# A change to a kernel

A Trainium2 kernel in raw Bass. Each change is traced through the code before it is run; then its result is given, and at the end why.

## The inputs

From the reference program:

~~~python
kernel_name = 'mk_decoder_preln_d2_seqx_r4_8cc0c0'
~~~

The reference program's inputs, by name, type and shape:

~~~text
x: float32 [8, 512, 256]
ctx_1024: float32 [8, 1024, 256]
L0_attn_A: float32 [64, 64]
L0_attn_dt_A: float32 []
L0_attn_B_w: float32 [64, 256]
L0_attn_B_b: float32 [64]
L0_attn_C_w: float32 [64, 256]
L0_attn_C_b: float32 [64]
L0_attn_D_w: float32 [256, 64]
L0_attn_D_b: float32 [256]
L0_attn_conv_w: float32 [256, 1, 3]
L0_attn_conv_b: float32 [256]
L0_attn_gate_w: float32 [512, 256]
L0_attn_gate_b: float32 [512]
L0_attn_ln_in_g: float32 [256]
L0_attn_ln_in_b: float32 [256]
L0_attn_ln_st_g: float32 [64]
L0_attn_ln_st_b: float32 [64]
L0_xattn_wq: float32 [256, 256]
L0_xattn_bq: float32 [256]
L0_xattn_wk: float32 [256, 256]
L0_xattn_bk: float32 [256]
L0_xattn_wv: float32 [256, 256]
L0_xattn_bv: float32 [256]
L0_xattn_wo: float32 [256, 256]
L0_xattn_bo: float32 [256]
L0_ffn_qweights: int32 [6, 256, 256]
L0_ffn_scales: float32 [6, 256, 16]
L0_ffn_biases: float32 [6, 256]
L0_ffn_lora_a: float32 [6, 32, 256]
L0_ffn_lora_b: float32 [6, 256, 32]
L0_ffn_ln_gamma: float32 [3, 256]
L0_ffn_ln_beta: float32 [3, 256]
L1_attn_qkv_w: float32 [768, 256]
L1_attn_qkv_b: float32 [768]
L1_attn_fc_w: float32 [256, 256]
L1_attn_fc_b: float32 [256]
L1_xattn_g1: float32 [256]
L1_xattn_b1: float32 [256]
L1_xattn_g2: float32 [256]
L1_xattn_b2: float32 [256]
L1_xattn_Wq: float32 [256, 1024]
L1_xattn_Wkv: float32 [256, 2048]
L1_xattn_Wout: float32 [1024, 256]
L1_ffn_w_gate: float32 [1024, 256]
L1_ffn_w_up: float32 [1024, 256]
L1_ffn_w_down: float32 [256, 1024]
~~~

## The kernel

This version passes the check below. Parts that the changes do not touch are left out, as marked.

~~~python
from contextlib import ExitStack
import concourse.bass as bass
from concourse import mybir
F32 = mybir.dt.float32
F32R = mybir.dt.float32r
BF16 = mybir.dt.bfloat16
I32 = mybir.dt.int32
ALU = mybir.AluOpType
ACT = mybir.ActivationFunctionType
AX = mybir.AxisListType
P = 128
B, T, D = 8, 512, 256
TC = 1024
NT = T // P
KD = D // P
S = 64
# ... lines 17 to 22 left out
DH = 16
# ... lines 24 to 31 left out
XD = 64
# ... lines 33 to 36 left out
CT = TC // P
class Pools:
    def __init__(self, nc, ctx, tag):
        self.nc, self.ctx, self.tag = nc, ctx, tag
    def sb(self, name, shape, dt=F32):
        return self.ctx.enter_context(self.nc.sbuf_tensor(f"{self.tag}_{name}", shape, dt))
    def ps(self, name, shape, dt=F32):
        return self.ctx.enter_context(self.nc.psum_tensor(f"{self.tag}_{name}", shape, dt))
def sems(nc, ctx, tag, names):
    made = [nc.alloc_semaphore(f"{tag}_{n}") for n in names.split()]
    ctx.extend(made)
    return made
class NormBuffers:
    def __init__(self, nc, ctx, semctx, tag, tiles=NT):
# ... lines 51 to 53 left out
        self.mv = pool.sb("mv", [P, tiles, 2])
        self.turn = pool.sb("turn", [P, 1])
        self.var_eps = pool.sb("var_eps", [P, tiles])
        self.rstd = pool.sb("rstd", [P, tiles])
        (self.stats_done, self.mv_done, self.eps_added, self.rstd_done, self.normed) = sems(
            nc, semctx, tag + "_ln", "stats_done mv_done eps_added rstd_done normed")
# ... lines 60 to 70 left out
    def apply(self, dve, n, src, dst):
        dve.wait_ge(self.rstd_done, n + 1)
        for j in range(self.tiles):
            dve.tensor_scalar(dst(j), src(j), self.mv[:, j, 0:1], self.rstd[:, j:j + 1],
                              ALU.subtract, ALU.mult).then_inc(self.normed, 1)
# ... lines 76 to 78 left out
    def on_gpsimd(self, pool, n, g):
        pool.wait_ge(self.mv_done, (n + 1) * self.tiles)
        pool.tensor_tensor(self.var_eps[:, :], self.mv[:, :, 1], g.eps[:, 0:self.tiles], ALU.add).then_inc(self.eps_added, 1)
        pool.wait_ge(self.eps_added, n + 1)
        pool.tensor_tensor(self.rstd[:, :], self.var_eps[:, :], g.neg_half[:, 0:self.tiles],
                           ALU.pow).then_inc(self.rstd_done, 1)
# ... lines 85 to 106 left out
        pool_ = Pools(nc, ctx, "cw")
# ... lines 108 to 131 left out
def ssm_inputs(nc, io, g, semctx):
    with ExitStack() as ctx:
        pool_ = Pools(nc, ctx, "si")
# ... lines 135 to 159 left out
        scaled = pool_.sb("scaled", [P, CT])
        shift = pool_.sb("shift", [P, CT])
        zeros = pool_.sb("zeros", [P, CT])
# ... lines 163 to 165 left out
        tp = pool_.ps("tp", [P, KD, T])
# ... lines 167 to 193 left out
        with nc.Block() as block:
# ... lines 195 to 365 left out
            def _(act):
                def norm_context(b):
                    act.wait_ge(shift_done, b + 1)
                    act.wait_ge(turned, 4 * b)
                    for j in range(CT):
                        act.activation(cn[:, j, :], raw[:, b % 2, j, :], ACT.Identity, bias=shift[:, j:j + 1],
                                       scale=cnorm.rstd[:, j:j + 1]).then_inc(cnorm.normed, 1)
                def pad(b):
# ... lines 374 to 376 left out
                    for c in range(KD):
                        act.activation(xpad[:, c, 1:T + 1], tp[:, c, :], ACT.Identity, bias=col("ln_in_b", c),
                                       scale=col("ln_in_g", c)).then_inc(xpad_done, 1)
                def keep_turned(b, r, c):
# ... lines 381 to 383 left out
                    act.activation(nf[:, r, c, :], t_ps[:, :], ACT.Identity, bias=col("xb1", c),
                                   scale=col("xg1", c)).then_inc(turn_kept, 1)
# ... lines 386 to 650 left out
def scan(nc, io, g, semctx):
    with ExitStack() as ctx:
        pool_ = Pools(nc, ctx, "sc")
# ... lines 654 to 681 left out
        cleared, u_ready, uT_ready, v_ready, sum_ready, sigma_ready, r_ready = sems(
# ... lines 683 to 944 left out
def ssm_outputs(nc, io, g, semctx):
    Y_STEPS = NT + 2
    with ExitStack() as ctx:
        pool_ = Pools(nc, ctx, "so")
# ... lines 949 to 962 left out
        cleared, w_loaded, sq_done, ms_done, eps_done, rs_done, y_step, yT_ready, yT_done, o_ready, o_added, o_gated = sems(
# ... lines 964 to 967 left out
        x_done = sems(nc, semctx, "so", "x_even x_odd")
        u_loaded = sems(nc, semctx, "so", " ".join(f"u_{n}" for n in range(B // 2)))
        with nc.Block() as block:
            @block.sync
            def _(sp):
                sp.wait_ge(cleared, 2)
# ... lines 974 to 997 left out
            def _(pe):
                pe.wait_ge(w_loaded, 32)
                xv = w.xv[:, :, :, T:2 * T]
                for b in range(B):
# ... lines 1002 to 1005 left out
                    for j in range(NT):
                        last = pe.transpose(yt_ps[:, j * P:(j + 1) * P], y[:, j, :], g.ident[:, :])
# ... lines 1008 to 1016 left out
            def _(act):
                for b in range(B):
# ... lines 1019 to 1022 left out
                    act.activation(y_t[:, :], yt_ps[:, :], ACT.Copy).then_inc(yT_done, 1)
                    values.keep(act, b, 2)
                    values.keep(act, b, 3)
                    if b == 0:
                        act.wait_ge(q_loaded, 16)
                        act.activation(q_high[:, :, :], q_raw[:, :, :], ACT.Copy).then_inc(q_high_done, 1)
            @block.gpsimd
            def _(pool):
# ... lines 1031 to 1035 left out
                def add(b, par, it, has_next):
# ... lines 1037 to 1041 left out
                    if 1 <= b <= KD:
                        pool.wait_ge(q_high_done, 1)
                        pool.tensor_tensor(q_low[:, b - 1, :], q_raw[:, b - 1, :], q_high[:, b - 1, :].bitcast(F32),
                                           ALU.subtract).then_inc(q_low_done, 1)
# ... lines 1046 to 1049 left out
            def _(dve):
                dve.memset(d_w[:, :], 0.0).then_inc(cleared, 1)
                dve.memset(y[:, :, :], 0.0).then_inc(cleared, 1)
                dve.wait_ge(cleared, 2)
                dve.wait_ge(w_loaded, 32)
                dve.tensor_scalar(vec64[:, 2, :], vec64[:, 2, :], S ** 0.5, None, ALU.mult).then_inc(cleared, 1)
                dve.wait_ge(cleared, 3)
                def normed_state(b, par, it):
                    us = u[:, b, :, :]
                    dve.wait_ge(u_loaded[b // 2], 16)
                    dve.tensor_tensor(sq[:, :, :], us, us, ALU.mult).then_inc(sq_done, 1)
                    dve.wait_ge(sq_done, b + 1)
                    dve.tensor_reduce(ms[:, :], sq[:, :, :], AX.X, ALU.add).then_inc(ms_done, 1)
                def times_c(b, par):
                    dve.wait_ge(rs_done, b + 1)
                    dve.wait_ge(yT_ready, b)
                    for j in range(NT):
                        dve.scalar_tensor_tensor(out=y[:, j, 0:S], in0=u[:, b, j, :], scalar=rs[:, j:j + 1],
                                                 in1=vec64[:, 2, :], op0=ALU.mult, op1=ALU.mult).then_inc(y_step, 1)
# ... lines 1069 to 1072 left out
                    dve.tensor_tensor(ys, ys, g.c[:, bass.ds(b * NT, NT), :], ALU.mult).then_inc(y_step, 1)
                def batch(b, par, it, has_next):
# ... lines 1075 to 1083 left out
                    dve.tensor_tensor(o[:, par, :, :], o[:, par, :, :], g.gate[:, bass.ds(b * NT, NT), :],
                                      ALU.mult).then_inc(o_gated, 1)
# ... lines 1086 to 1089 left out
def attention_inputs(nc, io, g, semctx, tag, own_keys, wq, wk, wv, bq, bk, qstack, kstack, vaug):
    KT = NT
    with ExitStack() as ctx:
        pool_ = Pools(nc, ctx, tag)
# ... lines 1094 to 1101 left out
        norm = NormBuffers(nc, ctx, semctx, tag)
        tp = pool_.ps("tp", [P, KD, T])
# ... lines 1104 to 1106 left out
        (w_loaded, ones_set, xT_ready, xT_done, q_ready, k_ready, v_ready, q_high, k_high, q_low, k_low, v_done, v_stored) = sems(
            nc, semctx, tag, "w_loaded ones_set xT_ready xT_done q_ready k_ready v_ready q_high k_high q_low k_low v_done v_stored")
        q_stored = sems(nc, semctx, tag, "q_stored_even q_stored_odd")
        k_stored = sems(nc, semctx, tag, "k_stored_even k_stored_odd")
# ... lines 1111 to 1116 left out
        with nc.Block() as block:
# ... lines 1118 to 1138 left out
            def _(pe):
                def turn(b):
                    pe.wait_ge(norm.normed, NT * b + NT)
                    for c in range(KD):
                        for j in range(NT):
                            last = pe.transpose(tp[:, c, j * P:(j + 1) * P], xn[:, j, c * P:(c + 1) * P], g.ident[:, :])
# ... lines 1145 to 1175 left out
            def _(act):
                def keep_turned(b):
                    act.wait_ge(xT_ready, b + 1)
                    for c in range(KD):
                        act.activation(xT[:, c, :], tp[:, c, :], ACT.Copy).then_inc(xT_done, 1)
                def batch(b, has_next):
# ... lines 1182 to 1184 left out
                    for m in range(KD):
                        act.activation(qparts[:, par, 0, m, :], q_ps[:, m, :], ACT.Identity, bias=g.col(bq, m)).then_inc(q_high, 1)
                    if own_keys:
                        act.wait_ge(k_ready, b + 1)
                        act.wait_ge(k_stored[par], 16 * STORES * (b // 2))
                        for m in range(KD):
                            act.activation(kparts[:, par, 0, m, :], k_ps[:, m, :], ACT.Identity, bias=g.col(bk, m)).then_inc(k_high, 1)
                        for r in range(VR):
                            act.wait_ge(v_ready, VR * b + r + 1)
                            act.wait_ge(v_stored, 16 * b)
                            for i in range(2):
                                act.activation(v1[:, :, 2 * r + i, :, 0:DH],
                                               v_ps[:, r % 2, i, :].rearrange("p (g h d) -> p g h d", g=GROUPS, h=GH),
                                               ACT.Copy).then_inc(v_done, 1)
# ... lines 1199 to 1204 left out
            def _(pool):
                pool.memset(v1[:, :, :, :, :], 1.0).then_inc(ones_set, 1)
                with pool.Fori(0, B) as b:
                    norm.on_gpsimd(pool, b, g)
            @block.vector
            def _(dve):
                def moments(b):
                    norm.moments(dve, b, lambda j: g.x[:, b * NT + j, :])
                def norm_batch(b):
                    norm.apply(dve, b, lambda j: g.x[:, b * NT + j, :], lambda j: xn[:, j, :])
                    if own_keys:
                        dve.wait_ge(norm.normed, NT * b + NT)
                        xb = g.x[:, bass.ds(b * NT, NT), :]
                        dve.tensor_tensor(xb, xb, xn[:, :, :], ALU.add)
                def low_part(b, m, full, bias, parts, high, low):
                    dve.wait_ge(high, KD * b + m + 1)
                    dve.scalar_tensor_tensor(out=parts[:, b % 2, 1, m, :], in0=full[:, m, :], scalar=g.col(bias, m),
                                             in1=parts[:, b % 2, 0, m, :].bitcast(F32), op0=ALU.add, op1=ALU.subtract).then_inc(low, 1)
# ... lines 1223 to 1248 left out
def attention(nc, io, g, semctx, tag, keys, qstack, kstack, vaug, wo, bo, bv, beside=None):
# ... lines 1250 to 1255 left out
    AHEAD = 6
    OUT, TURN, BACK = 0, 2, 3
    scale = DH ** -0.5
# ... lines 1259 to 1266 left out
    def pairs_of(unit, kt):
        first = MP * (unit + 1) + AHEAD + 2 * kt
# ... lines 1269 to 1273 left out
    m_turns.add("bias", 0)
    for j in range(MP + AHEAD):
# ... lines 1276 to 1292 left out
    with ExitStack() as ctx:
        pool_ = Pools(nc, ctx, tag)
# ... lines 1295 to 1308 left out
        bias = pool_.sb("bias", [P, D])
# ... lines 1310 to 1312 left out
        (w_loaded, ones_set, ones_loaded, cleared, m_ready, m_reduced, neg_done, neg_turned, shift_done, s_ready, p_done,
         pv_done, ot_done, turned, inv_done, on_done, back, on_t_done, bias_step, proj_ready, x_biased, x_done) = sems(
            nc, semctx, tag, "w_loaded ones_set ones_loaded cleared m_ready m_reduced neg_done neg_turned shift_done s_ready "
            "p_done pv_done ot_done turned inv_done on_done back on_t_done bias_step proj_ready x_biased x_done")
        loaded = sems(nc, semctx, tag, " ".join(f"loaded{u}" for u in range(GROUPS)))
        if beside:
            beside.semaphores(nc, semctx)
        with nc.Block() as block:
            @block.sync
            def _(sp):
# ... lines 1323 to 1333 left out
                def shift_rows(unit):
                    sp.wait_ge(neg_turned, unit + 1)
                    for i in range(2):
                        row = 64 * i + STACK
                        for r in range(2):
                            sp.dma_start(qs[row:row + 1, unit % GROUPS, r, :].rearrange("p (k q) -> p k q", k=NT).bitcast(F32),
                                         turned_neg[2 * i + r:P:32, :, :].rearrange("p x q -> p (x q)")).then_inc(shift_done, 16)
# ... lines 1341 to 1359 left out
            def _(pe):
# ... lines 1361 to 1367 left out
                def max_banks(kind, n):
# ... lines 1369 to 1375 left out
                    elif before == "bias":
# ... lines 1377 to 1401 left out
                def turn(unit):
                    pe.wait_ge(ot_done, unit + 1)
                    out = max_banks("turn", unit)
                    for qt in range(NT):
                        last = pe.transpose(out[:, 0, qt * P:(qt + 1) * P], ot[:, qt * P:(qt + 1) * P], g.ident[:, :])
                    last.then_inc(turned, 1)
                def turn_back(pair):
                    pe.wait_ge(on_done, 2 * pair + 2)
                    out = score_bank("back", pair)
                    for qt in range(NT):
                        last = pe.transpose(out[:, qt * P:(qt + 1) * P], on[:, qt, :], g.ident[:, :])
# ... lines 1413 to 1423 left out
                out = max_banks("bias", 0)
# ... lines 1425 to 1427 left out
                for j in range(MP + AHEAD):
                    max_pair(j)
                pe.wait_ge(ones_loaded, 32)
                for unit in range(UNITS):
                    u = unit % GROUPS
                    pe.wait_ge(shift_done, 64 * (unit + 1))
# ... lines 1434 to 1462 left out
            def _(act):
                def keep_output(unit):
                    act.wait_ge(pv_done, KT * (unit + 1))
                    act.wait_ge(turned, unit)
                    act.activation(ot[:, :], o_ps[:, :], ACT.Copy).then_inc(ot_done, 1)
                def keep_back(pair):
# ... lines 1469 to 1471 left out
                    act.activation(on_t[:, pair // KD % 2, pair % KD, :], s_ps[:, s_turns.bank("back", pair), :], ACT.Copy).then_inc(on_t_done, 1)
                def weight(unit, kt, h):
                    n = GH * (unit * KT + kt) + h
                    act.wait_ge(s_ready, n + 1)
                    act.activation(pr[:, 2 * (kt % 2) + h // 2, h % 2, :], s_ps[:, s_turns.bank("tile", n), :], ACT.Exp,
                                   scale=scale).then_inc(p_done, 1)
# ... lines 1478 to 1493 left out
            def _(pool):
                pool.memset(ones[:, :], 1.0).then_inc(ones_set, 1)
                pool.memset(neg[:, :, :], 0.0).then_inc(cleared, 1)
                pool.wait_ge(bias_step, KD + 2)
                for b in range(B):
                    xb = g.x[:, b * NT:(b + 1) * NT, :]
                    pool.tensor_tensor(xb, xb, bias[:, :].unsqueeze(1).broadcast_to([P, NT, D]), ALU.add).then_inc(x_biased, 1)
# ... lines 1501 to 1503 left out
            def _(dve):
# ... lines 1505 to 1512 left out
                def negate(unit):
# ... lines 1514 to 1517 left out
                    dve.wait_ge(shift_done, 64 * unit)
                    dve.transpose(turned_neg[:, :, :].rearrange("p x q -> p q x"), neg[:, :, :]).then_inc(neg_turned, 1)
                def normalise(unit):
# ... lines 1521 to 1527 left out
                    dve.tensor_tensor(on[:, :, half].rearrange("p q (h d) -> p q h d", h=GH), heads[:, :, :, 0:DH],
                                      inv[:, :, :].unsqueeze(3).broadcast_to([P, NT, GH, DH]), ALU.mult).then_inc(on_done, 1)
# ... lines 1530 to 1537 left out
                dve.tensor_tensor(bias[:, :], m_ps[:, m_turns.bank("bias", 0), 0, 0:D], g.row(bo), ALU.add).then_inc(bias_step, 1)
                dve.wait_ge(cleared, 1)
                for j in range(MP + AHEAD):
# ... lines 1541 to 1556 left out
FFN_BLOCKS = 3
# ... lines 1558 to 1560 left out
class LoraWeights:
    def __init__(self, nc, io, ctx):
        pool_ = Pools(nc, ctx, "fw")
# ... lines 1564 to 1568 left out
        pool_ = Pools(nc, ctx, "fq")
        self.q = pool_.sb("q", [P, 2 * FFN_BLOCKS, KD, D], I32)
        self.scl = pool_.sb("scl", [P, 2 * FFN_BLOCKS, KD, D])
    def semaphores(self, nc, semctx):
        self.loaded, self.scaled, self.dequant = sems(nc, semctx, "fw", "loaded scaled dequant")
# ... lines 1574 to 1582 left out
    def dequantise(self, pool):
        W = 2 * FFN_BLOCKS
        pool.wait_ge(self.loaded, 16 * (3 + W * KD))
        for i in range(W):
            pool.tensor_scalar(self.w[:, i, :, :], self.q[:, i, :, :], 1.0 / 7.5, -1.0, ALU.mult, ALU.add).then_inc(self.scaled, 1)
        for i in range(W):
            pool.wait_ge(self.scaled, W)
            pool.tensor_tensor(self.w[:, i, :, :], self.w[:, i, :, :], self.scl[:, i, :, :], ALU.mult).then_inc(self.dequant, 1)
        pool.wait_ge(self.dequant, W)
# ... lines 1592 to 1605 stand in the diff
        ht_lo = pool_.sb("ht_lo", [P, 2, KD, T], F32R)
        act_t = pool_.sb("act_t", [P, KD, T])
        act_hi = pool_.sb("act_hi", [P, 2, KD, T], F32R)
        act_lo = pool_.sb("act_lo", [P, 2, KD, T], F32R)
        bias_hi = pool_.sb("bias_hi", [64, FFN_BLOCKS, D], F32R)
        bias = pool_.sb("bias", [P, FFN_BLOCKS, D], F32R)
        ones = pool_.sb("ones", [P, P], F32R)
        in_norms = [NormBuffers(nc, ctx, semctx, f"ffi{a}") for a in range(2)]
        norms = [NormBuffers(nc, ctx, semctx, f"ff{a}") for a in range(2)]
        y_ps = [pool_.ps(f"y_ps{a}", [P, NT, D]) for a in range(2)]
# ... lines 1616 to 1621 stand in the diff
            "y_ready tp_ready act_done act_high act_low o_ready h_done back_ready x_done")
        def bank_of(i):
            if i < 4:
                return y_ps[i // 2][:, i % 2 * 2:i % 2 * 2 + 2, :]
            return o_ps[:, i - 4, :].rearrange("p (k n) -> p k n", k=KD)
        def enters_at(n):
            return n + AHEAD if n + AHEAD < B else None
        def leaves_at(n):
            return n - BACK if 0 <= n - BACK < B else None
        with nc.Block() as block:
            @block.tensor
            def _(pe):
                def lora(i):
                    for k in range(KD):
                        last = pe.matmul(bank_of(i)[:, k, :], la[:, i, k * P:(k + 1) * P], lb[:, i, :], start=True, stop=True)
                    last.then_inc(lora_ready, 1)
                def tp_free(n):
                    if n == 0:
                        pe.wait_ge(hT_copied, AHEAD)
                    elif enters_at(n - 1) is not None:
                        pe.wait_ge(hT_copied, n + AHEAD)
                    elif leaves_at(n - 1) is not None:
                        pe.wait_ge(x_done, n - BACK)
# ... lines 1645 to 1654 stand in the diff
                    tp_free(n)
                    for c in range(KD):
                        for j in range(NT):
                            last = pe.transpose(tp[:, c, j * P:(j + 1) * P], xn[:, n % 2, j, c * P:(c + 1) * P], g.ident[:, :])
                    last.then_inc(tp_ready, 1)
                def first_linear(n):
                    k, par = n // B, n % 2
                    pe.wait_ge(ht_low, n + 1)
# ... lines 1663 to 1666 left out
                    else:
                        pe.wait_ge(norms[par].normed, NT * (n // 2))
                    for j in range(NT):
                        rows = slice(j * P, (j + 1) * P)
                        pe.matmul(y_ps[par][:, j, :], ones[:, :], bias[:, k, :], start=True, stop=False)
                        for c in range(KD):
                            pe.matmul(y_ps[par][:, j, :], ht_hi[:, par, c, rows], w_hi[:, 2 * k, c, :], start=False, stop=False)
                            pe.matmul(y_ps[par][:, j, :], ht_hi[:, par, c, rows], w_lo[:, 2 * k, c, :], start=False, stop=False)
                            last = pe.matmul(y_ps[par][:, j, :], ht_lo[:, par, c, rows], w_hi[:, 2 * k, c, :], start=False,
# ... lines 1676 to 1678 left out
                def second_linear(n):
# ... lines 1680 to 1682 left out
                    if n == 0:
                        pe.wait_ge(w_added, W)
# ... lines 1685 to 1694 left out
                def leave(b, n):
                    pe.wait_ge(h_done, KD * (B * (FFN_BLOCKS - 1) + b + 1))
                    if n < STEPS:
                        pe.wait_ge(act_done, KD * (n + 1))
                    else:
                        pe.wait_ge(x_done, b)
                    for j in range(NT):
# ... lines 1702 to 1714 stand in the diff
                        turn(n)
                    if 0 < n <= STEPS:
                        second_linear(n - 1)
                    if enters_at(n) is not None:
                        pe.wait_ge(act_done, KD * (n + 1))
                        enter(enters_at(n))
                    if leaves_at(n) is not None:
                        leave(leaves_at(n), n)
                    if n + 2 < STEPS:
                        first_linear(n + 2)
            @block.scalar
            def _(act):
# ... lines 1727 to 1734 stand in the diff
                    if k:
                        act.wait_ge(h_done, KD * (n - B + 1))
                    else:
                        act.wait_ge(hT_copied, b + 1)
                    if n > 1:
                        act.wait_ge(y_ready, NT // 2 * (n - 1))
                    act.activation(ht_hi[:, par, :, :], hT[:, b, :, :], ACT.Copy).then_inc(ht_high, 1)
                def activate(n):
                    k, par = n // B, n % 2
                    act.wait_ge(tp_ready, n + 1)
                    act.wait_ge(act_low, n)
                    for c in range(KD):
                        act.activation(act_t[:, c, :], tp[:, c, :], ACT.Gelu, bias=g.col(f"ffn_b{k}", c),
                                       scale=g.col(f"ffn_g{k}", c)).then_inc(act_done, 1)
                    act.wait_ge(act_done, KD * (n + 1))
# ... lines 1750 to 1772 stand in the diff
                    pool.wait_ge(w_high, i + 1)
                    pool.tensor_tensor(w_lo[:, i, :, :], w[:, i, :, :], w_hi[:, i, :, :].bitcast(F32), ALU.subtract).then_inc(w_low, 1)
                def split_h(n):
                    b, par = n % B, n % 2
                    pool.wait_ge(ht_high, n + 1)
# ... lines 1778 to 1801 stand in the diff
                        split_h(n + 3)
                    if enters_at(n + 1) is not None:
# ... lines 1804 to 1819 stand in the diff
                        dve.wait_ge(y_ready, NT // 2 * n + half + 1)
                        norms[par].some_stats(dve, lambda j: y_ps[par][:, j, :], (2 * half, 2 * half + 1))
                    norms[par].aggregate(dve, n // 2)
                def apply(n):
                    par = n % 2
                    if n > 1:
                        dve.wait_ge(tp_ready, n - 1)
                    norms[par].apply(dve, n // 2, lambda j: y_ps[par][:, j, :], lambda j: xn[:, par, j, :])
# ... lines 1828 to 1832 left out
                def low_act(n):
                    par = n % 2
                    dve.wait_ge(act_high, n + 1)
                    dve.tensor_tensor(act_lo[:, par, :, :], act_t[:, :, :], act_hi[:, par, :, :].bitcast(F32),
                                      ALU.subtract).then_inc(act_low, 1)
                def add_x(b):
                    dve.wait_ge(back_ready, b + 1)
                    xb = g.x[:, b * NT:(b + 1) * NT, :]
                    dve.tensor_tensor(xb, xb, back_ps, ALU.add).then_inc(x_done, 1)
                in_moments(0)
                in_moments(1)
                dve.wait_ge(bias_high, 2)
# ... lines 1845 to 1870 stand in the diff
                        add_h(n - 1, 1)
                    if n < STEPS:
                        low_act(n)
                    if leaves_at(n) is not None:
                        add_x(leaves_at(n))
                    if enters_at(n + 1) is not None:
                        in_moments(enters_at(n + 1))
                    if n + 2 < STEPS:
                        moments(n + 2)
class LatentWeights:
    def __init__(self, nc, io, ctx):
        pool_ = Pools(nc, ctx, "lw")
# ... lines 1883 to 1886 left out
    def semaphores(self, nc, semctx):
        self.loaded, = sems(nc, semctx, "lw", "loaded")
# ... lines 1889 to 1893 left out
def latent_inputs(nc, io, g, semctx, weights):
    with ExitStack() as ctx:
        pool_ = Pools(nc, ctx, "li")
# ... lines 1897 to 1902 left out
        tp = pool_.ps("tp", [P, KD, T])
        lat_ready, nT_done, first_loaded, xv_loaded = sems(nc, semctx, "li", "lat_ready nT_done first_loaded xv_loaded")
        values = ContextValues(nc, ctx, semctx, "li", io, range(B, 2 * B))
        stored = sems(nc, semctx, "li", "stored_even stored_odd")
        weights.semaphores(nc, semctx)
        with nc.Block() as block:
# ... lines 1909 to 1926 left out
            def _(pe):
                pe.wait_ge(xv_loaded, 16)
                for b in range(B):
                    values.project(pe, b, 0, xv)
                    values.project(pe, b, 1, xv)
                    pe.wait_ge(xnorm2.normed, NT * b + NT)
                    if b:
                        pe.wait_ge(nT_done, KD * b)
                    for c in range(KD):
                        for j in range(NT):
                            last = pe.transpose(tp[:, c, j * P:(j + 1) * P], xn[:, j, c * P:(c + 1) * P], g.ident[:, :])
# ... lines 1938 to 1941 left out
            def _(act):
                for b in range(B):
# ... lines 1944 to 1949 left out
                    for c in range(KD):
                        act.activation(nT[:, par, c, :], tp[:, c, :], ACT.Identity, bias=g.col("xb2", c),
                                       scale=g.col("xg2", c)).then_inc(nT_done, 1)
# ... lines 1953 to 1957 left out
            def _(pool):
                for b in range(B):
                    xnorm.on_gpsimd(pool, b, g)
                    xnorm2.on_gpsimd(pool, b, g)
            @block.vector
            def _(dve):
                def moments(b, it, par):
                    xnorm.moments(dve, b, lambda j: g.x[:, b * NT + j, :])
                def batch(b, par, it, has_next):
                    if b:
                        dve.wait_ge(xnorm2.normed, NT * b)
                    xnorm.apply(dve, b, lambda j: g.x[:, b * NT + j, :], lambda j: x1[:, j, :])
                    dve.wait_ge(xnorm.normed, NT * b + NT)
# ... lines 1971 to 1974 left out
                    xnorm2.apply(dve, b, lambda j: x1[:, j, :], lambda j: xn[:, j, :])
                moments(0, 0, 0)
                batches_unrolled(batch)
def latent_attention(nc, io, g, semctx, weights):
    scale = XD ** -0.5
# ... lines 1980 to 1988 left out
    with ExitStack() as ctx:
        pool_ = Pools(nc, ctx, "la")
# ... lines 1991 to 2014 left out
        parts_loaded = sems(nc, semctx, "la", "parts_even parts_odd")
        ctx_high = sems(nc, semctx, "la", "ctx_high_even ctx_high_odd")
        ctx_low = sems(nc, semctx, "la", "ctx_low_even ctx_low_odd")
        ctx_v = sems(nc, semctx, "la", "ctx_v_even ctx_v_odd")
        (n_loaded, n_high, n_low, cleared, proj_ready, high_done, low_done, v_done, m_ready, m_reduced, neg_done, negT_ready,
         dup_done, shift_done, s_ready, p_done, pv_done, acc_done, ot_done, den_ready, den_kept, rden_done, on_done, out_ready, x_done) = sems(
            nc, semctx, "la", "n_loaded n_high n_low cleared proj_ready high_done low_done v_done m_ready m_reduced neg_done negT_ready "
            "dup_done shift_done s_ready p_done pv_done acc_done ot_done den_ready den_kept rden_done on_done out_ready x_done")
# ... lines 2023 to 2034 left out
        with nc.Block() as block:
# ... lines 2036 to 2073 left out
            def _(pe):
# ... lines 2075 to 2112 left out
                def shifts(unit):
                    pe.wait_ge(neg_done, unit + 1)
                    for qt in range(NT):
                        last = pe.transpose(misc[:, SHIFT_BANK, qt * P:(qt + 1) * P], neg[:, qt, :], g.ident[:, :])
# ... lines 2117 to 2147 left out
                def unit_steps(b, p, has_prev, has_next):
                    unit, par = b * XPAIRS + p, p % 2
                    np_, nb = (p + 1) % XPAIRS, b + (p + 1) // XPAIRS
                    pe.wait_ge(shift_done, 2 * unit + 2)
# ... lines 2152 to 2155 left out
                    for m in range(ROUNDS):
# ... lines 2157 to 2195 left out
                        if m == OUT and has_prev:
                            if has_next:
                                pe.wait_ge(shift_done, 2 * (unit + 2))
# ... lines 2199 to 2215 left out
            def _(act):
                def split_high(b):
                    act.wait_ge(n_loaded, 16 * b)
                    act.activation(n_parts[:, 0, :, :], nT[:, :, :], ACT.Copy).then_inc(n_high, 1)
                def high_parts(unit, par, i):
                    act.wait_ge(proj_ready, PROJ * unit + i + 1)
                    for h in range(2):
                        rows = slice(XD * h, XD * h + XD)
                        dst = q_hl[rows, par, h, :] if i == 0 else k_hh[rows, par, h, own]
                        act.activation(dst, misc[rows, BANK[i], :], ACT.Copy).then_inc(high_done, 1)
                def copy_v(unit, par):
                    act.wait_ge(proj_ready, PROJ * (unit + 1))
                    act.activation(vf[:, par, TC // P:XT, :], misc[:, BANK[2], :].rearrange("p (t n) -> p t n", t=4),
                                   ACT.Copy).then_inc(v_done, 1)
                def shift_rows(unit, par):
                    act.wait_ge(negT_ready, unit + 1)
                    for h in range(2):
                        act.activation(q_hs[XD:XD + 1, par, h, :], misc[32 * h:32 * h + 1, SHIFT_BANK, :], ACT.Copy).then_inc(shift_done, 1)
                def keep_output(unit):
                    act.wait_ge(pv_done, XT * (unit + 1))
                    act.wait_ge(on_done, unit)
                    act.activation(ot[:, :], o_ps[:, :], ACT.Copy).then_inc(ot_done, 1)
                def keep_sums(unit):
                    act.wait_ge(den_ready, unit + 1)
                    act.activation(den[:, :], misc[:, SUM_BANK, :], ACT.Copy).then_inc(den_kept, 1)
                def unit_steps(b, p, has_prev, has_next):
                    unit = b * XPAIRS + p
                    for m in range(ROUNDS):
                        if m == VALUES and has_next:
                            copy_v(unit + 1, (p + 1) % 2)
                        for st in (2 * m, 2 * m + 1):
# ... lines 2247 to 2249 left out
                            for h in range(2):
                                act.wait_ge(s_ready, 2 * (unit * XT + st) + h + 1)
                                act.activation(pr[:, st % LAG, h, :], s_ps[:, (2 * st + h) % 3, :], ACT.Exp, scale=scale).then_inc(p_done, 1)
# ... lines 2253 to 2266 left out
                act.wait_ge(cleared, CLEARS)
# ... lines 2268 to 2272 left out
            def _(pool):
                for n, (buf, value) in enumerate(((k_l1[XD:XD + 1, :, :, :].bitcast(F32), 1.0), (neg[:, :, :], 0.0),
                                                  (ones[:, :], 1.0))):
                    pool.memset(buf, value).then_inc(cleared, 1)
                    pool.wait_ge(cleared, n + 1)
                def unit_steps(b, p, has_prev, has_next):
                    unit = b * XPAIRS + p
                    for st in range(XT):
                        exps, total = pr[:, st % LAG, :, :], acc[:, p % 2, :, :]
                        if st == 0:
# ... lines 2283 to 2285 left out
                            pool.tensor_tensor(total, exps, ones[:, 0:1].unsqueeze(1).broadcast_to([P, 2, T]),
                                               ALU.mult).then_inc(acc_done, 1)
# ... lines 2288 to 2293 left out
            def _(dve):
                def split_low(b):
                    dve.wait_ge(n_high, b + 1)
                    dve.tensor_tensor(n_parts[:, 1, :, :], nT[:, :, :], n_parts[:, 0, :, :].bitcast(F32),
                                      ALU.subtract).then_inc(n_low, 1)
                def low_parts(unit, par, i):
                    for h in range(2):
# ... lines 2301 to 2307 left out
                        dve.tensor_tensor(low, misc[rows, BANK[i], :], high.bitcast(F32), ALU.subtract).then_inc(low_done, 1)
# ... lines 2309 to 2321 left out
                def normalise(unit):
# ... lines 2323 to 2325 left out
                    dve.tensor_tensor(on[:, :], ot[:, :], rden[:, :], ALU.mult).then_inc(on_done, 1)
# ... lines 2327 to 2359 left out
                dve.wait_ge(cleared, CLEARS)
# ... lines 2361 to 2370 left out
def ternary_ffn(nc, io, g, semctx):
    KI = INNER // P
    with ExitStack() as ctx:
        pool_ = Pools(nc, ctx, "tf")
# ... lines 2375 to 2399 left out
        norm = NormBuffers(nc, ctx, semctx, "tf")
        tp = pool_.ps("tp", [P, KD, T], BF16)
# ... lines 2402 to 2405 left out
        w_loaded = sems(nc, semctx, "tf", "gate_loaded up_loaded down_loaded")
        (setup, sum_ready, w_done, xstep, xround, xq_done, tp_ready, xT_done, g_ready, u_ready, gated_done, h_done,
         hstep, hr_done, hq_done, ht_ready, hT_done, y_ready, x_done, out_stored) = sems(
# ... lines 2409 to 2415 left out
        with nc.Block() as block:
# ... lines 2417 to 2425 left out
            def _(pe):
                def turn_tokens(b):
                    pe.wait_ge(xq_done, b + 1)
                    pe.wait_ge(xT_done, b)
                    for c in range(KD):
                        for j in range(NT):
                            last = pe.transpose(tp[:, c, j * P:(j + 1) * P], xq[:, j, c * P:(c + 1) * P], g.ident_bf[:, :])
# ... lines 2433 to 2473 left out
            def _(act):
                def keep_tokens(b):
                    act.wait_ge(tp_ready, b + 1)
                    act.wait_ge(u_ready, NT * b)
                    act.activation(xqT[:, :, :], tp[:, :, :], ACT.Copy).then_inc(xT_done, 1)
                def gate(b, par, j):
# ... lines 2480 to 2483 left out
                    act.activation(gated[:, j % 2, :], g_ps[:, :, :].rearrange("p a n -> p (a n)"), ACT.Silu,
                                   scale=unit[:, par, 0, j:j + 1]).then_inc(gated_done, 1)
                def turn(b, j):
# ... lines 2487 to 2489 left out
                    act.activation(hqT[:, :, :], ht_ps[:, :, :], ACT.Copy).then_inc(hT_done, 1)
# ... lines 2491 to 2601 left out
        pool_ = Pools(nc, ctx, "g")
        self.x = pool_.sb("x", [P, B * NT, D])
        self.ident = pool_.sb("ident", [P, P])
# ... lines 2605 to 2706 left out
        io[n] = nc.dram_tensor(f"scratch_{n}", shape, {"float32": F32, "bfloat16": BF16}[dt], kind="Internal").ap()
# ... lines 2708 to 2711 left out
~~~

## The check

Each version is built for the chip and then run in the instruction-level simulator with its race detector on. The run must end, and the outputs must be finite and agree with the reference within bounds. A version can fail by a data race, a semaphore race, a deadlock, NaN or inf, wrong values, a read of memory that it has not written, or a refusal by the build. The simulator fills memory that was never written with NaN and refuses most reads of bytes that still belong to an earlier tile.

## Change 1, to the kernel above

~~~diff
--- before.py
+++ after.py
@@ -1592,14 +1592,17 @@
 def lora_ffn(nc, io, g, semctx, weights):
     W = 2 * FFN_BLOCKS
     STEPS = FFN_BLOCKS * B
-    AHEAD = 4
+    AHEAD, EARLY = 4, 2
     BACK = STEPS - B + 2
     with ExitStack() as ctx:
         pool_ = Pools(nc, ctx, "ff")
         w, la, lb = weights.w, weights.la, weights.lb
         w_hi = pool_.sb("w_hi", [P, W, KD, D], F32R)
         w_lo = pool_.sb("w_lo", [P, W, KD, D], F32R)
-        xin = pool_.sb("xin", [P, NT, D])
+        xin = pool_.sb("xin", [P, 2, NT, D])
+        scaled = pool_.sb("scaled", [P, 2, NT])
+        shift = pool_.sb("shift", [P, 2, NT])
+        zeros = pool_.sb("zeros", [P, NT])
         xn = pool_.sb("xn", [P, 2, NT, D])
         hT = pool_.sb("hT", [P, B, KD, T])
         ht_hi = pool_.sb("ht_hi", [P, 2, KD, T], F32R)
@@ -1616,6 +1619,7 @@
         tp = pool_.ps("tp", [P, KD, T])
         o_ps = pool_.ps("o_ps", [P, KD, T])
         back_ps = tp[:, :, :].rearrange("p c t -> p (c t)").rearrange("p (j d) -> p j d", j=NT)
+        (scaled_done, shift_done, xin_done) = sems(nc, semctx, "ffi", "scaled_done shift_done xin_done")
         (cleared, bias_high, bias_low, lora_ready, w_added, w_high, w_low, in_ready, hT_copied, ht_high, ht_low, y_ready,
          tp_ready, act_done, act_high, act_low, o_ready, h_done, back_ready, x_done) = sems(
             nc, semctx, "ff", "cleared bias_high bias_low lora_ready w_added w_high w_low in_ready hT_copied ht_high ht_low "
@@ -1645,10 +1649,10 @@
                     else:
                         pe.wait_ge(act_done, KD * n)
                 def enter(b):
-                    pe.wait_ge(in_norms[b % 2].normed, NT * (b // 2 + 1))
+                    pe.wait_ge(xin_done, NT * (b + 1))
                     for c in range(KD):
                         for j in range(NT):
-                            last = pe.transpose(tp[:, c, j * P:(j + 1) * P], xin[:, j, c * P:(c + 1) * P], g.ident[:, :])
+                            last = pe.transpose(tp[:, c, j * P:(j + 1) * P], xin[:, b % 2, j, c * P:(c + 1) * P], g.ident[:, :])
                     last.then_inc(in_ready, 1)
                 def turn(n):
                     pe.wait_ge(norms[n % 2].normed, NT * (n // 2 + 1))
@@ -1702,13 +1706,16 @@
                         for c in range(KD):
                             last = pe.transpose(back_ps[:, j, c * P:(c + 1) * P], hT[:, b, c, j * P:(j + 1) * P], g.ident[:, :])
                     last.then_inc(back_ready, 1)
-                for i in range(W):
+                lora(0)
+                lora(1)
+                enter(0)
+                for i in range(2, W):
                     lora(i)
-                for b in range(AHEAD):
-                    if b:
-                        pe.wait_ge(hT_copied, b)
+                for b in range(1, AHEAD):
+                    pe.wait_ge(hT_copied, b)
+                    pe.wait_ge(ht_low, min(b, EARLY))
                     enter(b)
-                    if b in (1, 2):
+                    if b <= EARLY:
                         first_linear(b - 1)
                 for n in range(STEPS + 2):
                     if n < STEPS:
@@ -1727,8 +1734,17 @@
                 def weight_high(i):
                     act.wait_ge(w_added, i + 1)
                     act.activation(w_hi[:, i, :, :], w[:, i, :, :], ACT.Copy).then_inc(w_high, 1)
+                def apply_in(b):
+                    act.wait_ge(shift_done, b + 1)
+                    if b >= 2:
+                        act.wait_ge(in_ready, b - 1)
+                    for j in range(NT):
+                        act.activation(xin[:, b % 2, j, :], g.x[:, b * NT + j, :], ACT.Identity, bias=shift[:, b % 2, j:j + 1],
+                                       scale=in_norms[b % 2].rstd[:, j:j + 1]).then_inc(xin_done, 1)
                 def copy_in(b):
                     act.wait_ge(in_ready, b + 1)
+                    if b < EARLY:
+                        act.activation(ht_hi[:, b, :, :], tp[:, :, :], ACT.Copy).then_inc(ht_high, 1)
                     act.activation(hT[:, b, :, :], tp[:, :, :], ACT.Copy).then_inc(hT_copied, 1)
                 def split_h(n):
                     k, b, par = n // B, n % B, n % 2
@@ -1750,23 +1766,31 @@
                     if n > 1:
                         act.wait_ge(o_ready, KD * (n - 1))
                     act.activation(act_hi[:, par, :, :], act_t[:, :, :], ACT.Copy).then_inc(act_high, 1)
-                act.wait_ge(cleared, 2)
+                act.wait_ge(cleared, 3)
                 act.activation(bias[0:1, :, :], g.rows[0:1, FFN_ROW:FFN_ROW + FFN_BLOCKS, :], ACT.Copy).then_inc(bias_high, 1)
                 act.activation(bias_hi[32:33, :, :], g.rows[32:33, FFN_ROW:FFN_ROW + FFN_BLOCKS, :], ACT.Copy).then_inc(bias_high, 1)
-                for b in range(AHEAD):
-                    copy_in(b)
-                    if b < 2:
-                        split_h(b)
-                        weight_high(b)
-                for i in range(2, W):
-                    weight_high(i)
+                apply_in(0)
+                apply_in(1)
+                copy_in(0)
+                weight_high(0)
+                apply_in(2)
+                copy_in(1)
+                weight_high(1)
+                apply_in(3)
+                copy_in(2)
                 split_h(2)
+                copy_in(3)
+                apply_in(4)
                 for n in range(STEPS):
                     if n + 3 < STEPS:
                         split_h(n + 3)
                     activate(n)
                     if enters_at(n) is not None:
                         copy_in(enters_at(n))
+                    if enters_at(n + 1) is not None:
+                        apply_in(enters_at(n + 1))
+                    if n + 2 < W:
+                        weight_high(n + 2)
             @block.gpsimd
             def _(pool):
                 def weight_low(i):
@@ -1778,24 +1802,29 @@
                     pool.tensor_tensor(ht_lo[:, par, :, :], hT[:, b, :, :], ht_hi[:, par, :, :].bitcast(F32),
                                        ALU.subtract).then_inc(ht_low, 1)
                 def in_norm(b):
-                    in_norms[b % 2].on_gpsimd(pool, b // 2, g)
+                    norm = in_norms[b % 2]
+                    if b >= 2:
+                        pool.wait_ge(xin_done, NT * (b - 1))
+                    norm.on_gpsimd(pool, b // 2, g)
+                    pool.wait_ge(norm.rstd_done, b // 2 + 1)
+                    pool.tensor_tensor(scaled[:, b % 2, :], norm.mv[:, :, 0], norm.rstd[:, :], ALU.mult).then_inc(scaled_done, 1)
+                    pool.wait_ge(scaled_done, b + 1)
+                    pool.tensor_tensor(shift[:, b % 2, :], zeros[:, :], scaled[:, b % 2, :], ALU.subtract).then_inc(shift_done, 1)
                 def norm(n):
                     norms[n % 2].on_gpsimd(pool, n // 2, g)
+                pool.memset(zeros[:, :], 0.0).then_inc(cleared, 1)
                 pool.memset(bias[:, :, :].bitcast(F32), 0.0).then_inc(cleared, 1)
                 pool.memset(ones[:, :].bitcast(F32), 1.0).then_inc(cleared, 1)
+                pool.wait_ge(cleared, 3)
                 in_norm(0)
                 in_norm(1)
-                split_h(0)
                 weight_low(0)
+                weight_low(1)
                 in_norm(2)
                 in_norm(3)
-                split_h(1)
-                weight_low(1)
                 norm(0)
                 in_norm(4)
                 norm(1)
-                for i in range(2, W):
-                    weight_low(i)
                 split_h(2)
                 for n in range(STEPS):
                     if n + 3 < STEPS:
@@ -1804,16 +1833,20 @@
                         in_norm(enters_at(n + 1))
                     if n + 2 < STEPS:
                         norm(n + 2)
+                    if n + 2 < W:
+                        weight_low(n + 2)
             @block.vector
             def _(dve):
                 def add_lora(i):
                     dve.wait_ge(lora_ready, i + 1)
                     dve.tensor_tensor(w[:, i, :, :], w[:, i, :, :], bank_of(i), ALU.add).then_inc(w_added, 1)
                 def in_moments(b):
+                    if b >= 2:
+                        dve.wait_ge(shift_done, b - 1)
                     in_norms[b % 2].moments(dve, b // 2, lambda j: g.x[:, b * NT + j, :])
-                def in_apply(b):
-                    dve.wait_ge(in_ready, b)
-                    in_norms[b % 2].apply(dve, b // 2, lambda j: g.x[:, b * NT + j, :], lambda j: xin[:, j, :])
+                def early_low(b):
+                    dve.wait_ge(ht_high, b + 1)
+                    dve.tensor_tensor(ht_lo[:, b, :, :], tp[:, :, :], ht_hi[:, b, :, :].bitcast(F32), ALU.subtract).then_inc(ht_low, 1)
                 def moments(n):
                     par = n % 2
                     for half in range(2):
@@ -1845,26 +1878,20 @@
                 dve.tensor_tensor(bias[32:33, :, :], g.rows[32:33, FFN_ROW:FFN_ROW + FFN_BLOCKS, :],
                                   bias_hi[32:33, :, :].bitcast(F32), ALU.subtract).then_inc(bias_low, 1)
                 add_lora(0)
-                in_apply(0)
                 add_lora(1)
-                in_apply(1)
                 in_moments(2)
+                early_low(0)
                 in_moments(3)
-                add_lora(2)
-                add_lora(3)
-                in_apply(2)
-                in_apply(3)
+                for i in range(2, W):
+                    add_lora(i)
+                early_low(1)
                 moments(0)
                 in_moments(4)
                 moments(1)
-                add_lora(4)
-                add_lora(5)
                 apply(0)
                 for n in range(STEPS + 2):
                     if 0 < n <= STEPS:
                         add_h(n - 1, 0)
-                    if enters_at(n) is not None:
-                        in_apply(enters_at(n))
                     if n + 1 < STEPS:
                         apply(n + 1)
                     if 0 < n <= STEPS:
~~~

### Trace

1. Hunks in order.
 - Constants and buffers: `AHEAD, EARLY = 4, 2`. `xin` becomes [P, 2, NT, D]. New `scaled`, `shift` [P, 2, NT] and `zeros` [P, NT].
 - Semaphores: new `scaled_done`, `shift_done`, `xin_done`.
 - PE `enter(b)`: waits `xin_done` NT*(b+1) and reads `xin[:, b % 2]`.
 - PE prologue: `lora(0)`, `lora(1)`, `enter(0)`, `lora(2..5)`. Then b = 1..3 with waits on `hT_copied` b and `ht_low` min(b, 2), and `first_linear(b-1)` for b = 1, 2.
 - ACT: new `apply_in`. `copy_in` also writes `ht_hi[:, b]` for b < 2. New prologue; `weight_high(n + 2)` moves into the loop.
 - Pool: `in_norm` computes `scaled` and `shift`. `cleared` reaches 3. New order of `weight_low`, with the rest moved into the loop.
 - DVE: `in_apply` is removed, `early_low` is added, `in_moments` waits on `shift_done`, and the `add_lora` order is new.

2. Buffer growth and operands. `xin` adds 4096 B per partition, `scaled` and `shift` 32 B each, `zeros` 16 B. Some pools are left out, so no total can be formed. `early_low` reads `tp` (PSUM) and `ht_hi` (SBUF), one PSUM tensor input, and writes SBUF. The Pool operands `norm.mv`, `norm.rstd`, `zeros`, `scaled` and `shift` are all SBUF. These forms are legal.

3. `zeros` before its first read. `pool.memset(zeros...)` is followed by two memsets, each incrementing `cleared`, then `pool.wait_ge(cleared, 3)` before `in_norm(0)`. ACT waits `cleared` 3 before `bias`. Both need all three increments, so neither can pass early.

4. `shift` for b = 0 and 1. Pool `in_norm(0)`: `rstd_done` 1 is waited, `scaled_done` reaches 1 and is waited, then `shift_done` = 1. `in_norm(1)` gives 2. `mv_done` comes from `in_moments(0)` and `in_moments(1)` on DVE, which wait for nothing new because `if b >= 2` excludes them. Both complete.

5. First trips on ACT. `apply_in(0)` waits `shift_done` 1 and leaves `xin_done` = 4. `apply_in(1)` waits 2 and leaves 8. `copy_in(0)` waits `in_ready` 1; PE `enter(0)` needs `xin_done` 4, which is there. `ht_high` = 1, `hT_copied` = 1. `weight_high(0)` waits `w_added` 1, from DVE `add_lora(0)` after `lora(0)`, and gives `w_high` = 1. Next in the ACT stream is `apply_in(2)`, whose first line is `act.wait_ge(shift_done, b + 1)`, here 3.

6. Who raises `shift_done` to 3? Only the last line of Pool `in_norm` increments it, so the third increment is `in_norm(2)`. The Pool stream after the memsets reads `in_norm(0)`, `in_norm(1)`, `weight_low(0)`, `weight_low(1)`, `in_norm(2)`. `weight_low(0)` runs `pool.wait_ge(w_high, i + 1)` = 1, which is met. `weight_low(1)` runs the same wait with value 2.

7. Who raises `w_high` to 2? Only `weight_high` on ACT increments it, and the second call is `weight_high(1)`. The ACT stream is `weight_high(0)`, `apply_in(2)`, `copy_in(1)`, `weight_high(1)`. So `weight_high(1)` stands behind `apply_in(2)`. ACT needs `shift_done` 3, which stands behind Pool's wait for `w_high` 2. Pool needs `w_high` 2, which stands behind ACT's wait for `shift_done` 3. The Trainium skill's page on PSUM states that ScalarE, VectorE and GpSimdE queues are strict FIFO, so neither engine passes its blocked wait.

8. Could another engine break the cycle? DVE goes through `add_lora(0)`, `add_lora(1)`, `in_moments(2)` (`shift_done` 1, met), `early_low(0)` (`ht_high` 1, met), `in_moments(3)` (`shift_done` 2, met), and `add_lora(2..5)`. It then stops in `early_low(1)` at `ht_high` 2. It touches neither `w_high` nor `shift_done` by increment. PE passes `hT_copied` 1, `ht_low` 1 and `enter(1)` with `xin_done` 8. `first_linear(0)` may run depending on left-out lines 1663 to 1666, and PE then stops at the latest at b = 2 on `hT_copied` 2, which comes from `copy_in(1)`, also behind `apply_in(2)`. Nothing outside the pair frees it.

9. Was this cycle absent earlier? Before the change `in_norm(2)` stood after `weight_low(0)` only, and ACT's `weight_high(1)` waited for nothing that `in_norm(2)` made, because normalisation was done by DVE `in_apply`. The new ACT wait on `shift_done` and the moved `weight_low(1)` together close the loop.

10. Remaining places: `ht_low` is now incremented by DVE (1, 2) and Pool (3 onward). Pool's `split_h(2)` needs `ht_high` 3, which follows `hT_copied` 3, `enter(2)` and PE's wait for `ht_low` 2. The increments are ordered.

11. Is `tp` overwritten while `early_low(0)` reads it? `enter(1)` follows `pe.wait_ge(ht_low, min(b, EARLY))` = 1, and for b = 2 the value is 2. ACT's two reads of `tp` end at `hT_copied`. ACT and DVE reads of the same `tp` banks raise a question: `early_low(0)` waits only for `ht_high` 1, while the next ACT instruction copies `tp` into `hT`. Those two reads are unordered in one bank and quadrant, which the Trainium skill's PSUM page counts as a collision, reads against reads included. Whether the detector reports two reads is not shown in the printed lines; on a schedule it would be met before the hang.

12. `xin` reuse: `apply_in(2)` waits `in_ready` 1, the end of `enter(0)` on half 0. `shift` half 0 is rewritten by `in_norm(2)` after `xin_done` 4. Both are guarded.

13. Weighing: the cycle between ACT `apply_in(2)` and Pool `weight_low(1)` is formed by printed waits alone and holds on every schedule. The double read of `tp` is a lesser possibility, since both accesses only read. The forecast is that the run stops in the prologue of `lora_ffn` with ACT at `shift_done` 3 and Pool at `w_high` 2.

Verdict before the run: it deadlocks (chance of passing: 2 in 100).

### Result

The version failed with a data race.

~~~text
PsumBankConflict: PSUM bank conflict (core 0): DVE READ(ff_tp) and the earlier Activation READ(ff_tp) both use PSUM bank 4, partitions 0-31, and nothing orders them: the earlier instruction is Activation instruction #2626 and engine DVE is only synchronized with Activation instructions through #2625.
Prior Instruction I-26521 : ACT Activation out=[dt.float32@ff_hT_set:[[8192, 128], [1, 1024]]] in=[dt.float32@ff_tp_set:[[1024, 128], [1, 1024]], 0, 1, 0] func=ActivationFunctionType.Copy  update:S[ff_hT_copied]++1
Current Instruction I-27085 : DVE TensorTensor wait:S[ff_ht_high]>=1 out=[dt.float32r@ff_ht_lo_set:[[2048, 128], [1, 1024]]] in=[dt.float32@ff_tp_set:[[1024, 128], [1, 1024]], dt.float32@ff_ht_hi_set:[[2048, 128], [1, 1024]]] op=AluOpType.subtract  update:S[ff_ht_low]++1
~~~

## Trying a fix

Step 12 found it: DVE TensorTensor I-27085, `early_low(0)`, waits only `ht_high` 1, while Activation #2626 (I-26521) reads `ff_tp` bank 4 into `ff_hT`. Waiting `hT_copied` orders both. Step 7's cycle also stands, so `weight_low(1)` moves behind `in_norm(3)`.

~~~diff
--- before.py
+++ after.py
@@ -1820,7 +1820,7 @@
                 in_norm(1)
                 weight_low(0)
-                weight_low(1)
                 in_norm(2)
                 in_norm(3)
+                weight_low(1)
                 norm(0)
                 in_norm(4)
@@ -1847,4 +1847,5 @@
                 def early_low(b):
                     dve.wait_ge(ht_high, b + 1)
+                    dve.wait_ge(hT_copied, b + 1)
                     dve.tensor_tensor(ht_lo[:, b, :, :], tp[:, :, :], ht_hi[:, b, :, :].bitcast(F32), ALU.subtract).then_inc(ht_low, 1)
                 def moments(n):
~~~

`early_low(b)` now starts after both ACT reads of `tp`, and `enter(b + 1)` still waits for `ht_low`. Pool reaches `in_norm(2)` after `w_high` 1 alone, so `apply_in(2)`, `copy_in(1)` and `weight_high(1)` can follow. In the printed loop each wait has an earlier producer. The left-out waits of the norm's moments and the two linear layers remain the risk, since weight splitting now runs inside the loop. No buffer grows. Chance of passing: 76 in 100.

The patched version passed the check.

The run confirms that the two hunks together pass; neither was tested alone, and the patched version was not run on a chip. Adding the wait for `hT_copied` cures the collision. The kept `ht_high` wait is redundant. Given up is the overlap of `early_low(b)` with ACT's copy into `hT`. "Step 12 found it" is false: step 11 did, while step 12 treats `xin` reuse. The forecast named left-out waits as its risk.

## Why change 1 failed

The deciding rule is on the Trainium skill's PSUM page and in the message: two engines in one bank and quadrant need an order, read against read included. Before the change Pool's `split_h` made the early low parts from `hT` in SBUF, so DVE did not read `tp` there.

On a chip. Harm comes if the two accesses overlap: the page reports `PSUM_COLLISION`, status 1004 and mostly wrong data for colliding ScalarE and VectorE reads.

The trace in hindsight. Step 11 found the reported pair, yet called its reporting unsettled and its occurrence a matter of schedule. Step 13 then ranked it "a lesser possibility, since both accesses only read". The printed check does not name a PSUM bank conflict, so the doubt about reporting was fair, but step 11 had already cited the page's rule on reads, which makes step 13's reason no ground for a lower rank. The pair belongs to b = 0, before `apply_in(2)`, where step 7's cycle stops ACT. It should have ranked first.

The cycle of steps 6 to 8 holds on the printed code, but no run reported the hang, since the first version stopped at the conflict. The patched version lacks the cycle: it puts `in_norm(2)` and `in_norm(3)` before `weight_low(1)`. Step 9 omits that `split_h(0)` also stood before the old `in_norm(2)`, which does not alter its conclusion.

To carry over. When a change makes a second engine access a PSUM tile, check that each of its accesses is ordered, one way or the other, against every access of the first engine to that bank and quadrant, reads included, and rank a missing order at the first trip above a hang that comes later.
